# A change to a kernel

A Trainium2 kernel in raw Bass. Each change is traced through the code before it is run; then its result is given, and at the end why.

## The inputs

From the reference program:

~~~python
kernel_name = 'mk_lm_tower_d4_tok_ids1024_r4_bbac9d'
~~~

The reference program's inputs, by name, type and shape:

~~~text
x: int32 [8, 256]
L0_tok_weight: float32 [50257, 256]
L0_attn_ln1_g: float32 [256]
L0_attn_ln1_b: float32 [256]
L0_attn_ln2_g: float32 [256]
L0_attn_ln2_b: float32 [256]
L0_attn_Wr: float32 [256, 256]
L0_attn_Ww: float32 [256, 256]
L0_attn_Wk: float32 [256, 256]
L0_attn_Wv: float32 [256, 256]
L0_attn_Wo: float32 [256, 256]
L0_attn_time_decay: float32 [256]
L0_attn_time_first: float32 [256]
L0_attn_Wkey: float32 [1024, 256]
L0_attn_Wval: float32 [256, 1024]
L0_attn_Wrec: float32 [256, 256]
L0_ffn_gate_w: float32 [8, 256]
L0_ffn_w1: float32 [8, 256, 256]
L0_ffn_w2: float32 [8, 256, 256]
L0_ffn_w3: float32 [8, 256, 256]
L0_ffn_sw1: float32 [256, 256]
L0_ffn_sw2: float32 [256, 256]
L0_ffn_sw3: float32 [256, 256]
L0_ffn_expert_bias: float32 [8]
L1_attn_c_attn_w: float32 [768, 256]
L1_attn_c_attn_b: float32 [768]
L1_attn_q2l_w: float32 [32, 16]
L1_attn_q2l_b: float32 [32]
L1_attn_kv2l_w: float32 [32, 16]
L1_attn_kv2l_b: float32 [32]
L1_attn_l2o_w: float32 [16, 32]
L1_attn_l2o_b: float32 [16]
L1_attn_wqk_w: float32 [32, 32]
L1_attn_wqk_b: float32 [32]
L1_attn_cproj_w: float32 [256, 256]
L1_attn_cproj_b: float32 [256]
L1_ffn_router_w: float32 [256, 8]
L1_ffn_w_in: float32 [8, 256, 256]
L1_ffn_b_in: float32 [8, 256]
L1_ffn_w_out: float32 [8, 256, 256]
L1_ffn_b_out: float32 [8, 256]
L2_attn_Wq: float32 [256, 256]
L2_attn_bq: float32 [256]
L2_attn_Wk: float32 [256, 256]
L2_attn_bk: float32 [256]
L2_attn_Wv: float32 [256, 256]
L2_attn_bv: float32 [256]
L2_attn_Wo: float32 [256, 256]
L2_attn_bo: float32 [256]
L2_attn_idx_k: int32 [40]
L2_ffn_w_g: float32 [8, 256]
L2_ffn_c_fc: float32 [8, 256, 1024]
L2_ffn_c_proj: float32 [8, 1024, 256]
L3_attn_Wq: float32 [256, 256]
L3_attn_bq: float32 [256]
L3_attn_Wk: float32 [256, 256]
L3_attn_bk: float32 [256]
L3_attn_Wv: float32 [256, 256]
L3_attn_bv: float32 [256]
L3_attn_Wo: float32 [256, 256]
L3_attn_bo: float32 [256]
L3_attn_decay_params: float32 [16, 2]
L3_attn_mix_weights: float32 [16, 2]
L3_ffn_w_gate: float32 [1024, 256]
L3_ffn_w_up: float32 [1024, 256]
L3_ffn_w_down: float32 [256, 1024]
~~~

## The kernel

This version passes the check below. Parts that the changes do not touch are left out, as marked.

~~~python
from contextlib import ExitStack
import numpy as np
import concourse.bass as bass
from concourse import mybir
F32 = mybir.dt.float32
BF16 = mybir.dt.bfloat16
I32 = mybir.dt.int32
U32 = mybir.dt.uint32
ALU = mybir.AluOpType
ACT = mybir.ActivationFunctionType
AXX = mybir.AxisListType.X
ds = bass.ds
STAGES = 8
P = 128
D = 256
DC = D // P
B = 8
S = 256
ST = S // P
T = B * S
NT = T // P
# ... lines 22 to 69 left out
        last = pe.matmul(out, w[:, c, m0:m0 + m], xT[:, c, :], start=(c == 0), stop=(c == chunks - 1))
# ... lines 71 to 74 left out
        last = pe.matmul(out, xT[:, c, t * P:(t + 1) * P], w[:, c, :], start=(c == 0), stop=(c == chunks - 1))
# ... lines 76 to 103 left out
def embedding(nc, sh, x, table, load_next):
    BLK, QMAX, PART = 32, 31.0, 4
    NB = PART * D // BLK
    with ExitStack() as ctx, Signals(nc) as signals:
# ... lines 108 to 111 left out
        scale = sb("e_scale", [P, NB])
# ... lines 113 to 169 left out
def time_and_channel_mix(nc, sh, W, buf):
    FC = W["Wval"].shape[1]
    with ExitStack() as ctx, Signals(nc) as signals:
        sb = lambda name, shape, dt=F32: ctx.enter_context(nc.sbuf_tensor("a0_" + name, shape, dt))
        ps = lambda name, shape, dt=F32: ctx.enter_context(nc.psum_tensor("a0_" + name, shape, dt))
        sem = lambda name: signals("a0_" + name)
# ... lines 176 to 199 left out
        o_ready, key_ready, ksq_ready, rec_ready, trec_ready, val_ready = (
            sem(n) for n in ("o_ready", "key_ready", "ksq_ready", "rec_ready", "trec_ready", "val_ready"))
# ... lines 202 to 398 left out
K = 2
# ... lines 400 to 413 left out
def route(nc, sh, name, gate, kind, attn, bias=None):
    wt, attn_kind, attn_w = attn
    with ExitStack() as ctx, Signals(nc) as signals:
        sb = lambda n, shape, dt=F32: ctx.enter_context(nc.sbuf_tensor(f"{name}_{n}", shape, dt))
        ps = lambda n, shape, dt=F32: ctx.enter_context(nc.psum_tensor(f"{name}_{n}", shape, dt))
        sem = lambda n: signals(f"{name}_{n}")
        gw = sb("gw", [P, DC, E])
        bias_row = sb("bias", [P, E])
# ... lines 422 to 432 left out
        w2 = sb("w2", [P, K, NT])
# ... lines 434 to 444 left out
        w_in, var, rst, consts = sem("w_in"), sem("var"), sem("rst"), sem("consts")
# ... lines 446 to 449 left out
        with nc.Block() as block:
# ... lines 451 to 489 left out
            def _(a):
                a.drain().then_inc(xn_free, 2)
                with a.Fori(0, B // 2) as k:
                    for p in range(2):
                        a.wait_ge(turned_ready, k * 2 + p + 1)
                        a.copy(xT[p][:], turned[p][:]).then_inc(xT_ready, 1)
                        a.copy(sh.xn_all[:, ds(k * 2 * ST + p * ST, ST), :], xn[p][:]).then_inc(xn_free, 1)
# ... lines 497 to 499 left out
            def _(v):
# ... lines 501 to 521 left out
                v.wait_ge(w_in, 16 if bias is None else 32)
# ... lines 523 to 641 left out
def dispatch(g, sh, buf, sent, scaled=None, scaled_ready=None):
    for j in range(KT):
# ... lines 644 to 646 left out
        g.indirect_dma_start(out=buf, out_offset=bass.IndirectOffsetOnAxis(
            ap=sh.slot[:, j:j + 1].bitcast(U32), axis=0), in_=src, in_offset=None).then_inc(sent, 16)
# ... lines 649 to 651 left out
        if j % SCALED_GROUP == SCALED_GROUP - 1:
            v.drain().then_inc(scaled_ready, 1)
# ... lines 654 to 659 stand in the diff
        sem = lambda n: signals(f"{name}_{n}")
# ... lines 661 to 667 stand in the diff
        sg = sb("sg", [P, DC, TILE])
        hT = sb("hT", [P, DC, TILE])
# ... lines 670 to 672 left out
        p_u = [ps(f"p_u{p}", [P, DC, TILE]) for p in range(2)] if gated else None
        p_o = [ps(f"p_o{p}", [P, TB, D]) for p in range(2)]
# ... lines 675 to 696 stand in the diff
                    sp.dma_start(xin[p][:], sh.xn_all[:, ds(i * ST, ST), :]).then_inc(x_in[p], 16)
# ... lines 698 to 707 stand in the diff
                    for p in range(2):
                        load_sequence(p, p)
# ... lines 710 to 723 left out
            def _(pe):
                def turn_tile(i, k, p):
                    pe.wait_ge(x_in[p], k * 16 + 16)
# ... lines 727 to 733 stand in the diff
                    if gated:
                        for c in range(DC):
                            last = project(pe, p_u[p][:, c, :], w3[p], xT[p], c * P)
                        last.then_inc(u_ready, 1)
# ... lines 738 to 743 stand in the diff
                turn_tile(0, 0, 0)
                with pe.Fori(0, n_tiles // 2 - 1) as k:
# ... lines 746 to 750 left out
            def _(a):
                def copy_turned(i, p):
                    a.wait_ge(turned, i + 1)
                    a.copy(xT[p][:], p_t[p][:]).then_inc(xT_ready, 1)
                def store(i, p):
                    a.wait_ge(y_ready, i + 1)
                    a.dma_start(rows(obuf, i), y[p][:]).then_inc(stored[p], 16)
                def tile(i, p, first, ahead):
                    a.wait_ge(g_ready, i + 1)
                    if gated:
                        a.activation(sg[:], p_g[p][:], ACT.Silu).then_inc(sg_ready, 1)
# ... lines 762 to 768 stand in the diff
                    if not first:
                        store(i - 1, 1 - p)
                a.preload_act_table(ACT.Silu if gated else ACT.Gelu_apprx_tanh)
# ... lines 772 to 784 left out
            def _(v):
                def tile(i, k, p, reused):
                    if gated:
                        v.wait_ge(sg_ready, i + 1)
                        v.wait_ge(u_ready, i + 1)
                        v.tensor_tensor(hT[:], sg[:], p_u[p][:], ALU.mult).then_inc(h_ready, 1)
                    v.wait_ge(o_ready, i + 1)
                    if reused:
                        v.wait_ge(stored[p], k * 16)
                    if gated:
                        v.tensor_copy(y[p][:], p_o[p][:]).then_inc(y_ready, 1)
                    else:
                        v.tensor_tensor(y[p][:], p_o[p][:], bc(bo[p][:], [P, TB, D]), ALU.add).then_inc(y_ready, 1)
# ... lines 798 to 804 left out
H = 16
HD = D // H
# ... lines 807 to 876 left out
    wt.bq, wt.bk, wt.bo = sb("bq", [P, DC]), sb("bk", [P, DC]), sb("bo", [P, D])
    if kind == "latent":
        wt.bvf = sb("bvf", [P, DC])
        wt.bd_q, wt.bd_k, wt.bd_o = (sb(n, [P, 2, P]) for n in ("bd_q", "bd_k", "bd_o"))
        wt.bd_kv, wt.bd_qk = sb("bd_kv", [P, D]), sb("bd_qk", [P, P])
        wt.rot, wt.cos, wt.sin = sb("rot", [P, P]), sb("cos", [P, S]), sb("sin", [P, S])
        wt.bl_q, wt.bl_k, wt.bl_qk, wt.bl_o = (sb(n, [P, 1]) for n in ("bl_q", "bl_k", "bl_qk", "bl_o"))
        wt.bl_v = sb("bl_v", [P, LAT])
    else:
        wt.bv, wt.parity = sb("bv", [P, D]), sb("parity", [P, 2])
# ... lines 887 to 894 left out
def load_attention(sp, wt, kind, w, cleared, came):
    def load(dst, src, **how):
        sp.dma_start(dst, src, **how).then_inc(came, 16)
        loads.append(dst)
# ... lines 899 to 939 left out
def attention(nc, sh, name, kind, wt, results, shared=False, masks=None):
    latent, sparse, decayed = kind == "latent", kind == "sparse", kind == "decay"
    V = LAT if latent else HD
    CC = H * V // P
# ... lines 944 to 949 stand in the diff
        sem = lambda n: signals(f"{name}_{n}")
        stats, mv, rstd = sb("stats", [P, ST, 6]), sb("mv", [P, ST, 2]), sb("rstd", [P, ST, 1])
        xn = sb("xn", [P, ST, D])
        xT = sb("xT", [P, DC, S])
        Wq, Wk, Wv, Wo, bq, bk, bo = wt.Wq, wt.Wk, wt.Wv, wt.Wo, wt.bq, wt.bk, wt.bo
# ... lines 955 to 957 left out
        prT = [sb(f"prT{i}", [P, SW]) for i in range(2)]
# ... lines 959 to 964 left out
        A, Bk, Dk = (ps(n, [P, 2, 512]) for n in ("A", "B", "D"))
        C = ps("C", [P, 2, 512])
        halves = lambda bank: bank.rearrange("p (a s) -> p a s", a=2)
        chunks4 = lambda t: t[:].rearrange("p b (a s) -> p (b a) s", a=2)
        D0, D1, C1 = halves(Dk[:, 0, :]), halves(Dk[:, 1, :]), halves(C[:, 1, :])
        c_ps = chunks4(C)[:, 0:CC, :]
        z = {n: sem(n) for n in (
            "gathered0", "gathered1", "shared0", "shared1", "added", "var", "rst", "xn_ready", "turned", "xT_ready", "q_ps", "k_ps", "v_ps", "q_ready", "k_ready",
            "v_ready", "s_ps", "neg_ready", "exp_ready", "pT_ps", "pT_ready", "o_ps", "rden_ready", "rwide_ready", "r_ps",
            "ctx_read", "ctx_ready", "out_ps", "out_read", "consts")}
        if latent:
            qf, kf, vf = (sb(n, [P, DC, S]) for n in ("qf", "kf", "vf"))
            ql, kl, qr, t1, t2 = (sb(n, [P, 4, S]) for n in ("ql", "kl", "qr", "t1", "t2"))
            kr, qq = ([sb(f"{n}{p}", [P, 4, S]) for p in range(2)] for n in ("kr", "qq"))
            vl = [sb(f"vl{p}", [P, ST, H, LAT]) for p in range(2)]
            bvf, bd_q, bd_k, bd_kv, bd_o, bd_qk = wt.bvf, wt.bd_q, wt.bd_k, wt.bd_kv, wt.bd_o, wt.bd_qk
            rot, cos, sin = wt.rot, wt.cos, wt.sin
            bl_q, bl_k, bl_qk, bl_o, bl_v = wt.bl_q, wt.bl_k, wt.bl_qk, wt.bl_o, wt.bl_v
            mask = sb("mask", [P, SW])
            yT = sb("yT", [P, DC, S])
            z.update({n: sem(n) for n in (
                "ql_ps", "kl_ps", "vl_ps", "rq_ps", "rk_ps", "qk_ps", "vf_ready", "ql_ready",
                "kl_ready", "vl_ready", "qcos_ready", "kcos_ready", "qsin_ready", "ksin_ready", "qr_ready", "kr_ready",
                "qq_ready", "y_ps", "y_ready")})
            keys, qrows = kr, [qq, qq]
        else:
            qe, qo, kT = ([sb(f"{n}{p}", [P, DC, S]) for p in range(2)] for n in ("qe", "qo", "kT"))
# ... lines 992 to 998 stand in the diff
        if sparse:
# ... lines 1000 to 1007 left out
            headsel = sb("headsel", [H, D])
            smax, ssum = sb("smax", [P, ST, H]), sb("ssum", [P, ST, H])
            mwork, best8 = sb("mwork", [H, S]), sb("best8", [H, 8])
            mrow = [sb(f"mrow{p}", [H, S]) for p in range(2)]
# ... lines 1012 to 1015 left out
            z.update({n: sem(n) for n in (
# ... lines 1017 to 1030 left out
        with nc.Block() as block:
# ... lines 1032 to 1040 left out
            def _(g):
# ... lines 1042 to 1074 left out
                def widen(b):
                    g.wait_ge(z["rden_ready"], b + 1)
                    g.tensor_copy(rwide[:], rden[:].unsqueeze(3).broadcast_to([P, ST, H, V])).then_inc(z["rwide_ready"], 1)
                for b in range(B):
                    rstd_of(g, sh, mv, rstd, z["var"], z["rst"], b + 1)
                    if latent:
                        g.wait_ge(z["ql_ready"], b + 1)
                        g.tensor_tensor(t1[:], ql[:], bc(cos[:], [P, 4, S]), ALU.mult).then_inc(z["qcos_ready"], 1)
                        g.wait_ge(z["qcos_ready"], b + 1)
                        g.wait_ge(z["qsin_ready"], b + 1)
                        g.tensor_tensor(qr[:], t1[:], t2[:], ALU.add).then_inc(z["qr_ready"], 1)
                        g.wait_ge(z["kl_ready"], b + 1)
                        g.wait_ge(z["qr_ready"], b + 1)
                        g.tensor_tensor(t1[:], kl[:], bc(cos[:], [P, 4, S]), ALU.mult).then_inc(z["kcos_ready"], 1)
# ... lines 1089 to 1095 left out
            def _(pe):
                def scores(b, p, h):
                    c, r, odd = head_rows(h)
                    rows = slice(r, r + GROUP_ROWS)
                    for t in range(ST):
                        last = pe.matmul(A[:, h % 2, SCOL[t]:SCOL[t] + KEYS[t]], qrows[odd][p][rows, c, t * P:(t + 1) * P],
                                         keys[p][rows, c, 0:KEYS[t]], start=True, stop=True)
# ... lines 1103 to 1108 stand in the diff
                def turn_probs(b, h):
                    pe.wait_ge(z["exp_ready"], b * H + h + 1)
                    for t in range(ST):
                        for kb in range(KEYS[t] // P):
                            at = t * P if kb == 0 else S + (t * P if not latent else 0)
                            last = pe.transpose(Bk[:, h % 2, at:at + P], pr[h % 2][:, SCOL[t] + kb * P:SCOL[t] + (kb + 1) * P],
                                                sh.ident[:])
                    last.then_inc(z["pT_ps"], 1)
                def values(b, p, h):
                    pe.wait_ge(z["pT_ready"], b * H + h + 1)
                    c, r, odd = head_rows(h)
                    out = c_ps[r:r + GROUP_ROWS, c, :]
                    for kb in range(ST):
                        v_ = vl[p][:, kb, h, :] if latent else (ve, vo)[odd][p][:, kb, h // 2, :, :].rearrange("p a d -> p (a d)")
                        q0 = S - P if latent and kb else 0
                        last = pe.matmul(out[:, q0:S], v_, prT[h % 2][:, kb * S:kb * S + S - q0],
                                         start=(kb == 0 and (latent or not odd)),
                                         stop=(kb == ST - 1 and (latent or odd == 1)))
                    if h == H - 1:
                        last.then_inc(z["o_ps"], 1)
                def prepare(b, p, step):
                    if step == 4:
                        pe.wait_ge(z["xn_ready"], b + 1)
                        turn(pe, D0, xn, sh.ident[:]).then_inc(z["turned"], 1)
                        if sparse:
                            for c in range(DC):
                                for t in range(ST):
                                    last = pe.matmul(D1[:, c, 0:SAMPLES], xn[:, t, c * P:(c + 1) * P], pick[:, t, :],
                                                     start=(t == 0), stop=(t == ST - 1))
                            last.then_inc(z["xs_ps"], 1)
                    if step == 5:
                        pe.wait_ge(z["xT_ready"], b + 1)
# ... lines 1141 to 1161 stand in the diff
                                for j in range(4):
                                    blocks = stat in (bd_q, bd_k)
# ... lines 1164 to 1170 stand in the diff
                                    last = pe.matmul(Dk[:, t, c * D:(c + 1) * D], vf[:, c, t * P:(t + 1) * P], bd_kv[:],
                                                     start=True, stop=True)
                            last.then_inc(z["vl_ps"], 1)
                        return
                    if step == 7:
                        if sparse:
                            pe.wait_ge(z["xs_ready"], b + 1)
                        for t in range(ST):
                            last = project_rows(pe, D1[:, t, :], xT, Wv, t)
# ... lines 1180 to 1185 stand in the diff
                            for k in range(DC):
                                last = pe.matmul(C1[:, c, 64:65], Wv[:, k, c * P:(c + 1) * P], xsum[:, k:k + 1],
                                                 start=(k == 0), stop=(k == DC - 1))
                        last.then_inc(z["ks_ps"], 1)
                    if sparse and step in (10, 11):
                        t = step - 10
                        pe.wait_ge(z["kd_ready"], b + 1)
                        pe.wait_ge(z["v_ready"], b + 1)
                        if t:
                            pe.wait_ge(z["ss_read"], b * ST + 1)
                        else:
                            pe.wait_ge(z["k_ready"], b + 1)
# ... lines 1198 to 1202 left out
                    if sparse and step == 12:
                        pe.wait_ge(z["stand_ready"], b + 1)
                        for t in range(ST):
# ... lines 1206 to 1212 stand in the diff
                                last = pe.transpose(chunks4(Dk)[:, c, t * P:(t + 1) * P],
# ... lines 1214 to 1224 stand in the diff
                            for c in range(DC):
                                for j in range(2):
                                    last = pe.matmul(D0[:, c, :], bd_o[:, j, :], cT[:, 2 * c + j, :], start=(j == 0),
                                                     stop=(j == 1))
                            last.then_inc(z["y_ps"], 1)
                    if step == 3:
                        if latent:
                            pe.wait_ge(z["y_ready"], b + 1)
                        for t in range(ST):
                            last = project_rows(pe, (D1 if latent else C1)[:, t, :], yT if latent else cT, Wo, t)
                        last.then_inc(z["out_ps"], 1)
                def sequence(b, p, before, after):
                    for h in range(H):
# ... lines 1238 to 1254 stand in the diff
                            if h == 5 and before:
                                pe.wait_ge(z["out_read"], b)
                            prepare(b + 1, 1 - p, h)
                def first():
                    if sparse:
# ... lines 1260 to 1270 left out
            def _(a):
                def exps(b, p, h):
                    a.wait_ge(z["neg_ready"], b * H + h + 1)
                    for t in range(ST):
                        cols = slice(SCOL[t], SCOL[t] + KEYS[t])
                        src = sm[h % 2][:, cols] if latent or decayed else A[:, h % 2, cols]
                        a.activation(pr[h % 2][:, cols], src, ACT.Exp, bias=negmax[:, h, t:t + 1],
                                     accum_out=rsum[p][:, t, h:h + 1])
                    a.drain().then_inc(z["exp_ready"], 1)
                def copy_turned(b, h):
                    a.wait_ge(z["pT_ps"], b * H + h + 1)
                    a.copy(prT[h % 2][:], Bk[:, h % 2, 0:SW]).then_inc(z["pT_ready"], 1)
                def prepare(b, p, step):
                    if step == 4:
                        a.wait_ge(z["turned"], b + 1)
                        if sparse:
                            for c in range(DC):
                                a.activation(xT[:, c, :], D0[:, c, :], ACT.Identity, accum_out=xsum[:, c:c + 1])
                            a.drain().then_inc(z["xT_ready"], 1)
                            a.wait_ge(z["xs_ps"], b + 1)
                            a.copy(xsT[:], D1[:, :, 0:SAMPLES]).then_inc(z["xs_ready"], 1)
                        else:
# ... lines 1293 to 1318 stand in the diff
                                                    scale=float(HD) ** -0.5)
                        last.then_inc(z["q_ready"], 1)
                    if step == 6:
                        a.wait_ge(z["k_ps"], b + 1)
                        for c in range(DC):
                            last = a.activation(kT[p][:, c, :], D0[:, c, :], ACT.Identity, bias=bk[:, c:c + 1])
                        last.then_inc(z["k_ready"], 1)
                    if sparse and step == 8:
                        a.wait_ge(z["ks_ps"], b + 1)
                        for c in range(DC):
                            a.activation(ksT[:, c, :], C1[:, c, 0:SAMPLES], ACT.Identity, bias=bk[:, c:c + 1])
                            a.activation(meanT[p][:, 0, c:c + 1], C1[:, c, 64:65], ACT.Identity, bias=bvc[:, c:c + 1],
                                         scale=1.0 / S)
                        a.drain().then_inc(z["ks_ready"], 1)
                def tail(b, p, step):
                    if step == 0:
                        a.wait_ge(z["o_ps"], b + 1)
                        a.copy(ctx_raw[:], c_ps).then_inc(z["ctx_read"], 1)
                    if latent and step == 2:
                        a.wait_ge(z["y_ps"], b + 1)
                        a.activation(yT[:], D0, ACT.Identity, bias=bl_o[:, 0:1]).then_inc(z["y_ready"], 1)
                def sequence(b, p, before, after):
                    for h in range(H):
                        if h + 1 < H:
# ... lines 1343 to 1349 stand in the diff
                        if after:
                            prepare(b + 1, 1 - p, h)
                def first():
                    if not latent:
                        a.wait_ge(z["bqp_ready"], 1)
# ... lines 1355 to 1362 left out
            def _(v):
                def row_max(b, h):
                    v.wait_ge(z["s_ps"], b * H + h + 1)
# ... lines 1366 to 1373 left out
                    if latent:
                        for t in range(ST):
                            v.tensor_reduce(negmax[:, h, t:t + 1], src[:, SCOL[t]:SCOL[t] + KEYS[t]], AXX, ALU.max, negate=True)
                        v.drain().then_inc(z["neg_ready"], 1)
                    else:
                        v.tensor_reduce(negmax[:, h, :], src.rearrange("p (t k) -> p t k", t=ST), AXX, ALU.max,
                                        negate=True).then_inc(z["neg_ready"], 1)
                def copy_turned(b, h):
                    v.wait_ge(z["pT_ps"], b * H + h + 1)
                    v.tensor_copy(prT[h % 2][:], Bk[:, h % 2, 0:SW]).then_inc(z["pT_ready"], 1)
                def sum_samples(b, t):
                    v.wait_ge(z["ss_ps"], b * ST + t + 1)
                    for c in range(DC):
                        bank = (Dk[:, 0, :], C[:, 1, :])[c] if t == 0 else (Dk[:, 1, :], Dk[:, 0, :])[c]
                        src = bank[:, 0:8 * SAMPLES].rearrange("p (h u) -> p h u", u=SAMPLES)
# ... lines 1389 to 1407 left out
                def prepare(b, p, step):
# ... lines 1409 to 1419 left out
                    if step == 3:
                        v.wait_ge(z["rst"], b + 1)
                        for t in range(ST):
                            v.tensor_scalar(xn[:, t, :], sh.h[:, ds(b * ST + t, 1), :], mv[:, t, 0:1], rstd[:, t, 0:1],
                                            ALU.subtract, ALU.mult)
                        v.drain().then_inc(z["xn_ready"], 1)
# ... lines 1426 to 1447 stand in the diff
                            for t in range(ST):
                                v.tensor_tensor(dst[:, t, :, i, :], D1[:, t, :].rearrange("p (n a d) -> p n a d", a=2, d=HD)[:, :, i, :],
                                                bv[:].rearrange("p (n a d) -> p n a d", a=2, d=HD)[:, :, i, :], ALU.add)
                        v.drain().then_inc(z["v_ready"], 1)
                    if sparse:
# ... lines 1453 to 1474 left out
                        if step == 15:
                            v.tensor_scalar(mrow[p][:], mwork[:], NEG, None, ALU.is_equal)
                            v.drain().then_inc(z["rows_ready"], 1)
                def reciprocals(b, p):
                    v.wait_ge(z["exp_ready"], b * H + H)
                    v.reciprocal(rden[:], rsum[p][:]).then_inc(z["rden_ready"], 1)
                def tail(b, p, step):
                    if step == 1:
                        if sparse:
                            v.wait_ge(z["kept_ps"], b + 1)
# ... lines 1485 to 1487 left out
                        v.wait_ge(z["r_ps"], b + 1)
# ... lines 1489 to 1500 left out
                def sequence(b, p, before, after):
                    for h in range(H):
                        if h + 1 < H:
                            row_max(b, h + 1)
                        elif after:
# ... lines 1506 to 1512 stand in the diff
                        if after:
                            prepare(b + 1, 1 - p, h)
                def first():
                    if latent:
                        v.wait_ge(z["consts"], 1)
                    else:
# ... lines 1519 to 1524 left out
                        v.drain().then_inc(z["bqp_ready"], 1)
# ... lines 1526 to 1545 left out
def capacity_experts(nc, sh, buf, obuf, c_fc, c_proj, masks, decay_params, mix_weights):
# ... lines 1547 to 1552 left out
    with ExitStack() as ctx, Signals(nc) as signals:
        sb = lambda n, shape, dt=F32: ctx.enter_context(nc.sbuf_tensor("x2_" + n, shape, dt))
        ps = lambda n, shape, dt=F32: ctx.enter_context(nc.psum_tensor("x2_" + n, shape, dt))
        sem = lambda n: signals("x2_" + n)
# ... lines 1557 to 1566 left out
        x_in, wf_in, wp_in, stored = ([sem(f"{n}{p}") for p in range(2)] for n in ("x_in", "wf_in", "wp_in", "stored"))
        turned, xT_ready, g_ready, relu_ready, h_ready, o_ready, y_ready = (
            sem(n) for n in ("turned", "xT_ready", "g_ready", "relu_ready", "h_ready", "o_ready", "y_ready"))
        sent = sem("sent")
        decays = DecayMasks(nc, ctx, signals, masks, decay_params, mix_weights)
        rows = lambda m, e: m[ds(e * CAP, CAP), :].rearrange("(p t) d -> p t d", t=CB)
        with nc.Block() as block:
            @block.sync
            def _(sp):
                def load_x(e, p):
                    sp.dma_start(xin[p][:], rows(buf, e)).then_inc(x_in[p], 16)
                def load(e, p):
                    sp.dma_start(wf[p][:].rearrange("p c n -> p (c n)"), c_fc[ds(e, 1), :, :].rearrange("a p n -> (a p) n")
                                 ).then_inc(wf_in[p], 16)
                    sp.dma_start(wp[p][:].rearrange("p c n -> p (c n)"), c_proj[ds(e, 1), :, :].rearrange("a p n -> (a p) n")
                                 ).then_inc(wp_in[p], 16)
# ... lines 1583 to 1588 left out
                with sp.Fori(1, E // 2) as k:
                    for p in range(2):
                        sp.wait_ge(turned, k * 2 + (p - 1))
                        load_x(k * 2 + p, p)
                        sp.wait_ge(o_ready, k * (2 * CB) + (p - 1) * CB)
# ... lines 1594 to 1599 left out
            def _(pe):
# ... lines 1601 to 1607 left out
                def expert(e, k, p, ahead):
# ... lines 1609 to 1620 left out
                    pe.wait_ge(h_ready, e * GROUPS + GROUPS)
                    pe.wait_ge(wp_in[p], k * 16 + 16)
                    for t in range(CB):
                        if t >= 2:
                            pe.wait_ge(y_ready, e * CB + t - 1)
# ... lines 1626 to 1628 left out
                        last.then_inc(o_ready, 1)
# ... lines 1630 to 1636 left out
            def _(a):
                def copy_turned(e, p):
# ... lines 1639 to 1641 left out
                    a.copy(xT[p][:, :, 4 * P:CAP], p_t[DC][:, 0:DC, :]).then_inc(xT_ready, 1)
                def store(e, p):
                    a.wait_ge(y_ready, e * CB + CB)
                    a.dma_start(rows(obuf, e), y[p][:]).then_inc(stored[p], 16)
                def expert(e, p, first, ahead):
                    for n in range(GROUPS):
                        a.wait_ge(g_ready, e * GROUPS + n + 1)
                        if n >= GB:
                            a.wait_ge(h_ready, e * GROUPS + n - GB + 1)
# ... lines 1651 to 1668 left out
            def _(v):
                def expert(e, k, p, reused):
                    for n in range(GROUPS):
                        f, half = n // 2, n % 2
                        v.wait_ge(relu_ready, e * GROUPS + n + 1)
                        v.tensor_tensor(hT[:, f, half * HALF:(half + 1) * HALF], r[n % GB][:], r[n % GB][:], ALU.mult
                                        ).then_inc(h_ready, 1)
                    if reused:
                        v.wait_ge(stored[p], k * 16)
                    for t in range(CB):
                        v.wait_ge(o_ready, e * CB + t + 1)
                        v.tensor_copy(y[p][:, t, :], p_o[t % 2][:]).then_inc(y_ready, 1)
# ... lines 1681 to 1686 left out
def quantised_ffn(nc, sh, w_gate, w_up, w_down):
# ... lines 1688 to 1693 left out
    with ExitStack() as ctx, Signals(nc) as signals:
        sb = lambda n, shape, dt=F32: ctx.enter_context(nc.sbuf_tensor("q_" + n, shape, dt))
        ps = lambda n, shape, dt=F32: ctx.enter_context(nc.psum_tensor("q_" + n, shape, dt))
        sem = lambda n: signals("q_" + n)
# ... lines 1698 to 1715 left out
        w_in, asum_ready, wsum_ready, var, rst, halves_set = (
            sem(n) for n in ("w_in", "asum_ready", "wsum_ready", "var", "rst", "halves_set"))
        wq_ready, xq_ready, turned, xT_ready, g_ready, u_ready, sg_ready, bank_free, pq_ready, pT_ps, pT_ready, d_ready = (
# ... lines 1719 to 1729 left out
        with nc.Block() as block:
# ... lines 1731 to 1741 left out
            def _(pe):
# ... lines 1743 to 1763 left out
                def step(n, p, ahead):
# ... lines 1765 to 1770 left out
                    pe.wait_ge(pT_ready, n + 1)
# ... lines 1772 to 1777 left out
            def _(a):
# ... lines 1779 to 1784 left out
                def gated(n, p):
# ... lines 1786 to 1791 left out
                def step(n, p, ahead):
                    if ahead:
                        gated(n + 1, 1 - p)
                    a.wait_ge(pT_ps, n + 1)
                    a.copy(pqT[p][:], p_T[p][:]).then_inc(pT_ready, 1)
                blocks(a, lambda: gated(0, 0), step)
            @block.vector
            def _(v):
# ... lines 1800 to 1821 left out
                v.wait_ge(w_in, 48)
# ... lines 1823 to 1841 left out
                def levels(n, p):
                    for i in range(HALVES):
                        half = sg[p][:, i * HALF:(i + 1) * HALF]
                        v.wait_ge(sg_ready, n * HALVES + i + 1)
                        v.wait_ge(u_ready, n * HALVES + i + 1)
# ... lines 1847 to 1922 left out
def _chunked(*mats):
    parts = [m.reshape(m.shape[0], -1, 128, m.shape[2]).transpose(0, 2, 1, 3).reshape(m.shape[0], 128, -1)
             for m in mats]
    return np.ascontiguousarray(np.concatenate(parts, axis=2))
def kernel(**inputs):
# ... lines 1928 to 1936 left out
        arrays[name] = np.ascontiguousarray(turned(a[name]))
    arrays["L0_ffn_experts"] = _chunked(*(turned(np.concatenate([a[f"L0_ffn_w{m}"], a[f"L0_ffn_sw{m}"][None]]))
# ... lines 1939 to 1945 stand in the diff
    angle = (np.arange(S, dtype=np.float32)[None, :]
             * (1.0 / 10000.0 ** (2.0 * pair / LAT)).astype(np.float32)[:, None]).astype(np.float32)
# ... lines 1948 to 1961 left out
~~~

## The check

Each version is built for the chip and then run in the instruction-level simulator with its race detector on. The run must end, and the outputs must be finite and agree with the reference within bounds. A version can fail by a data race, a semaphore race, a deadlock, NaN or inf, wrong values, a read of memory that it has not written, or a refusal by the build. The simulator fills memory that was never written with NaN and refuses most reads of bytes that still belong to an earlier tile. The race detector takes semaphore waits and drains, with what follows from them, as order. Queue order serves between TensorE's matmuls and transposes, except in the row-tile case below; on another engine it does not order a compute instruction's write after an earlier compute instruction's read, whatever the distance. It also counts as data races, when nothing orders them, two engines on one PSUM bank and 32-partition quadrant, reads included; two matmuls from different row tiles of one tiling mode into one bank and quadrant; and two Pool instructions in which different Q7 cores both read or both write the same 16 partitions, the cores being counted from each operand's start partition. A wait on an engine's compute instruction covers its earlier compute instructions. Most reads of SBUF or PSUM bytes last written under another tensor's name are refused, padding included.

## Change 1, to the kernel above

~~~diff
--- before.py
+++ after.py
@@ -654,6 +654,7 @@
 def expert_tiles(nc, sh, name, buf, obuf, wts, n_tiles, gated, b_out=None):
     NM = 3 if gated else 2
     WCOLS = wts.shape[2]
+    W2 = WCOLS - DC * D
     with ExitStack() as ctx, Signals(nc) as signals:
         sb = lambda n, shape, dt=F32: ctx.enter_context(nc.sbuf_tensor(f"{name}_{n}", shape, dt))
         ps = lambda n, shape, dt=F32: ctx.enter_context(nc.psum_tensor(f"{name}_{n}", shape, dt))
@@ -661,7 +662,7 @@
         wbuf = [sb(f"w{p}", [P, WCOLS]) for p in range(2)]
         w1 = [w[:, 0:DC * D].rearrange("p (c n) -> p c n", c=DC) for w in wbuf]
         w3 = [w[:, DC * D:2 * DC * D].rearrange("p (c n) -> p c n", c=DC) for w in wbuf]
-        w2 = [w[:, (NM - 1) * DC * D:NM * DC * D].rearrange("p (c n) -> p c n", c=DC) for w in wbuf]
+        w2 = [w[:, W2:WCOLS].rearrange("p (c n) -> p c n", c=DC) for w in wbuf]
         bo = [sb(f"bo{p}", [P, D]) for p in range(2)] if not gated else None
         xin = [sb(f"xin{p}", [P, TB, D]) for p in range(2)]
         xT = [sb(f"xT{p}", [P, DC, TILE]) for p in range(2)]
@@ -675,22 +676,26 @@
         scaled = sb("scaled", [P, KT, D]) if gated else None
         scaled_ready, sent = sem("scaled_ready"), sem("sent")
         x_in = [sem(f"x_in{p}") for p in range(2)]
-        w_in = [sem(f"w_in{p}") for p in range(2)]
+        w_in, w2_in = ([sem(f"{n}{p}") for p in range(2)] for n in ("w_in", "w2_in"))
         stored = [sem(f"stored{p}") for p in range(2)]
         turned, xT_ready, g_ready, u_ready, sg_ready, h_ready, o_ready, y_ready, bank_free = (
             sem(n) for n in ("turned", "xT_ready", "g_ready", "u_ready", "sg_ready", "h_ready", "o_ready", "y_ready",
                              "bank_free"))
         rows = lambda m, i: m[ds(i * TILE, TILE), :].rearrange("(p t) d -> p t d", t=TB)
-        W_DMAS = 1 if gated else 2
+        W2_DMAS = 1 if gated else 2
         with nc.Block() as block:
             @block.sync
             def _(sp):
-                def load(i, p):
+                def load(i, p, before_w2=None):
                     e = sp.value_load(sh.tile_expert[0:1, ds(i, 1)], min_val=0, max_val=wts.shape[0] - 1)
-                    sp.dma_start(wbuf[p][:], wts[ds(e, 1), :, :].rearrange("a p n -> (a p) n")).then_inc(w_in[p], 16)
+                    matrices = wts[ds(e, 1), :, :].rearrange("a p n -> (a p) n")
+                    sp.dma_start(wbuf[p][:, 0:W2], matrices[:, 0:W2]).then_inc(w_in[p], 16)
+                    if before_w2:
+                        before_w2()
+                    sp.dma_start(wbuf[p][:, W2:WCOLS], matrices[:, W2:WCOLS]).then_inc(w2_in[p], 16)
                     if not gated:
                         sp.dma_start(bo[p][:], b_out[ds(e, 1), :].rearrange("a n -> (a n)").partition_broadcast(P)
-                                     ).then_inc(w_in[p], 16)
+                                     ).then_inc(w2_in[p], 16)
                 def load_x(i, p):
                     sp.dma_start(xin[p][:], rows(buf, i)).then_inc(x_in[p], 16)
                 def load_sequence(i, p):
@@ -698,10 +703,12 @@
                 def reload(k, p, rows_of):
                     sp.wait_ge(turned, k * 2 + (p - 1))
                     rows_of(k * 2 + p, p)
-                    sp.wait_ge(o_ready, k * 2 + (p - 1))
-                    if not gated:
-                        sp.wait_ge(y_ready, k * 2 + (p - 1))
-                    load(k * 2 + p, p)
+                    sp.wait_ge(u_ready if gated else h_ready, k * 2 + (p - 1))
+                    def used():
+                        sp.wait_ge(o_ready, k * 2 + (p - 1))
+                        if not gated:
+                            sp.wait_ge(y_ready, k * 2 + (p - 1))
+                    load(k * 2 + p, p, used)
                 for p in range(2):
                     load(p, p)
                 if gated:
@@ -727,7 +734,7 @@
                     turn(pe, p_t[p], xin[p], sh.ident[:]).then_inc(turned, 1)
                 def tile(i, k, p, ahead):
                     pe.wait_ge(xT_ready, i + 1)
-                    pe.wait_ge(w_in[p], k * (16 * W_DMAS) + 16 * W_DMAS)
+                    pe.wait_ge(w_in[p], k * 16 + 16)
                     for c in range(DC):
                         last = project(pe, p_g[p][:, c, :], w1[p], xT[p], c * P)
                     last.then_inc(g_ready, 1)
@@ -738,6 +745,7 @@
                     if ahead:
                         turn_tile(i + 1, k + p, 1 - p)
                     pe.wait_ge(h_ready, i + 1)
+                    pe.wait_ge(w2_in[p], k * (16 * W2_DMAS) + 16 * W2_DMAS)
                     for t in range(TB):
                         last = project_rows(pe, p_o[p][:, t, :], hT, w2[p], t)
                     last.then_inc(o_ready, 1)
@@ -762,7 +770,7 @@
                     else:
                         for c in range(DC):
                             last = a.activation(hT[:, c, :], p_g[p][:, c, :], ACT.Gelu_apprx_tanh,
-                                                bias=wbuf[p][:, 4 * D + c:4 * D + c + 1])
+                                                bias=wbuf[p][:, W2 - DC + c:W2 - DC + c + 1])
                         last.then_inc(h_ready, 1)
                     if ahead:
                         copy_turned(i + 1, 1 - p)
@@ -944,6 +952,7 @@
     KEYS = [P * (t + 1) if latent else S for t in range(ST)]
     SCOL = [sum(KEYS[:t]) for t in range(ST)]
     SW = sum(KEYS)
+    ACT_COPIES = [not sparse or h >= 7 for h in range(H)]
     with ExitStack() as ctx, Signals(nc) as signals:
         sb = lambda n, shape, dt=F32: ctx.enter_context(nc.sbuf_tensor(f"{name}_{n}", shape, dt))
         ps = lambda n, shape, dt=F32: ctx.enter_context(nc.psum_tensor(f"{name}_{n}", shape, dt))
@@ -992,7 +1001,7 @@
             ve, vo = ([sb(f"{n}{p}", [P, ST, H // 2, 2, HD]) for p in range(2)] for n in ("ve", "vo"))
             bv, parity = wt.bv, wt.parity
             bqp = sb("bqp", [P, 2, DC])
-            z.update({n: sem(n) for n in ("bqp_ready",)})
+            z.update({n: sem(n) for n in ("bqp_ready", "qo_ready")})
             keys, qrows = kT, [qe, qo]
         if latent or decayed:
             sm = [sb(f"sm{i}", [P, SW]) for i in range(2)]
@@ -1103,6 +1112,8 @@
                     last.then_inc(z["s_ps"], 1)
                 def first_scores(b, p):
                     pe.wait_ge(z["qq_ready" if latent else "q_ready"], b + 1)
+                    if not latent:
+                        pe.wait_ge(z["qo_ready"], b + 1)
                     pe.wait_ge(z["kr_ready" if latent else "k_ready"], b + 1)
                     pe.wait_ge(z["vl_ready" if latent else "v_ready"], b + 1)
                     scores(b, p, 0)
@@ -1141,21 +1152,21 @@
                         for c in range(DC):
                             last = project(pe, (D1 if latent else C1)[:, c, :], Wq, xT, c * P)
                         last.then_inc(z["q_ps"], 1)
-                    if step == 6:
+                    if step == (5 if latent else 6):
                         for c in range(DC):
                             last = project(pe, D0[:, c, :], Wk, xT, c * P)
                         last.then_inc(z["k_ps"], 1)
                     if latent:
                         whole = chunks4(Dk)
-                        if step == 7:
+                        if step == 6:
                             pe.wait_ge(z["q_ready"], b + 1)
                             for c in range(DC):
                                 last = project(pe, D1[:, c, :], Wv, xT, c * P)
                             last.then_inc(z["v_ps"], 1)
                         for at, src, stat, ready, done in (
-                                (8, qf, bd_q, ("k_ready", "vf_ready"), "ql_ps"), (9, kf, bd_k, ("ql_ready",), "kl_ps"),
-                                (11, ql, rot, ("vl_ready",), "rq_ps"), (12, kl, rot, ("qsin_ready",), "rk_ps"),
-                                (13, qr, bd_qk, ("qr_ready", "ksin_ready"), "qk_ps")):
+                                (7, qf, bd_q, ("k_ready", "vf_ready"), "ql_ps"), (8, kf, bd_k, ("ql_ready",), "kl_ps"),
+                                (10, ql, rot, ("vl_ready",), "rq_ps"), (11, kl, rot, ("qsin_ready",), "rk_ps"),
+                                (12, qr, bd_qk, ("qr_ready", "ksin_ready"), "qk_ps")):
                             if step == at:
                                 for n in ready:
                                     pe.wait_ge(z[n], b + 1)
@@ -1164,7 +1175,7 @@
                                     last = pe.matmul(whole[:, j, :], stat[:, j % 2, :] if blocks else stat[:],
                                                      src[:, j // 2 if blocks else j, :], start=True, stop=True)
                                 last.then_inc(z[done], 1)
-                        if step == 10:
+                        if step == 9:
                             pe.wait_ge(z["kl_ready"], b + 1)
                             for t in range(ST):
                                 for c in range(DC):
@@ -1180,6 +1191,7 @@
                         last.then_inc(z["v_ps"], 1)
                     if sparse and step == 8:
                         pe.wait_ge(z["q_ready"], b + 1)
+                        pe.wait_ge(z["qo_ready"], b + 1)
                         for c in range(DC):
                             project(pe, C1[:, c, 0:SAMPLES], Wk, xsT, c * P)
                         for c in range(DC):
@@ -1206,7 +1218,12 @@
                             last = pe.transpose(D1[0:H, 0, t * P:(t + 1) * P], smax[:, t, :], sh.ident[:])
                         last.then_inc(z["m_ps"], 1)
                 def tail(b, p, step):
-                    if step == 0:
+                    if sparse and step == 0:
+                        pe.wait_ge(z["rows_ready"], b + 1)
+                        for c in range(DC):
+                            last = pe.matmul(D1[:, c, :], headsel[:, c * P:(c + 1) * P], mrow[p][:], start=True, stop=True)
+                        last.then_inc(z["kept_ps"], 1)
+                    if step == 1:
                         pe.wait_ge(z["rwide_ready"], b + 1)
                         for t in range(ST):
                             for c in range(CC):
@@ -1214,11 +1231,6 @@
                                                     rwide[:, t, :, :].rearrange("p h v -> p (h v)")[:, c * P:(c + 1) * P],
                                                     sh.ident[:])
                         last.then_inc(z["r_ps"], 1)
-                        if sparse:
-                            pe.wait_ge(z["rows_ready"], b + 1)
-                            for c in range(DC):
-                                last = pe.matmul(D1[:, c, :], headsel[:, c * P:(c + 1) * P], mrow[p][:], start=True, stop=True)
-                            last.then_inc(z["kept_ps"], 1)
                     if step == 2:
                         pe.wait_ge(z["ctx_ready"], b + 1)
                         if latent:
@@ -1238,17 +1250,16 @@
                         turn_probs(b, h)
                         if h + 2 < H:
                             scores(b, p, h + 2)
-                        elif after:
-                            if h + 2 == H:
-                                first_scores(b + 1, 1 - p)
-                            else:
-                                scores(b + 1, 1 - p, 1)
                         if h >= 1:
                             if h == 1 and before:
                                 pe.wait_ge(z["ctx_read"], b)
                             values(b, p, h - 1)
                         elif before:
                             values(b - 1, 1 - p, H - 1)
+                        if after and h + 2 == H:
+                            first_scores(b + 1, 1 - p)
+                        elif after and h + 2 > H:
+                            scores(b + 1, 1 - p, 1)
                         if before:
                             tail(b - 1, 1 - p, h)
                         if after:
@@ -1293,26 +1304,25 @@
                             a.copy(xT[:], D0).then_inc(z["xT_ready"], 1)
                     if latent:
                         for at, dst, src, bias, came, done in (
-                                (5, qf, D1, bq, "q_ps", "q_ready"), (6, kf, D0, bk, "k_ps", "k_ready"),
-                                (7, vf, D1, bvf, "v_ps", "vf_ready")):
+                                (5, qf, D1, bq, "q_ps", "q_ready"), (5, kf, D0, bk, "k_ps", "k_ready"),
+                                (6, vf, D1, bvf, "v_ps", "vf_ready")):
                             if step == at:
                                 a.wait_ge(z[came], b + 1)
                                 for c in range(DC):
                                     last = a.activation(dst[:, c, :], src[:, c, :], ACT.Identity, bias=bias[:, c:c + 1])
                                 last.then_inc(z[done], 1)
                         for at, dst, bias, came, done in (
-                                (8, ql, bl_q, "ql_ps", "ql_ready"), (9, kl, bl_k, "kl_ps", "kl_ready"),
-                                (13, qq[p], bl_qk, "qk_ps", "qq_ready")):
+                                (7, ql, bl_q, "ql_ps", "ql_ready"), (8, kl, bl_k, "kl_ps", "kl_ready"),
+                                (12, qq[p], bl_qk, "qk_ps", "qq_ready")):
                             if step == at:
                                 a.wait_ge(z[came], b + 1)
                                 a.activation(dst[:], chunks4(Dk), ACT.Identity, bias=bias[:, 0:1]).then_inc(z[done], 1)
                         return
                     if step == 5:
                         a.wait_ge(z["q_ps"], b + 1)
-                        for i, q in enumerate((qe[p], qo[p])):
-                            for c in range(DC):
-                                last = a.activation(q[:, c, :], C1[:, c, :], ACT.Identity, bias=bqp[:, i, c:c + 1],
-                                                    scale=parity[:, i:i + 1])
+                        for c in range(DC):
+                            last = a.activation(qe[p][:, c, :], C1[:, c, :], ACT.Identity, bias=bqp[:, 0, c:c + 1],
+                                                scale=parity[:, 0:1])
                         if sparse:
                             for c in range(DC):
                                 last = a.activation(qs[:, c, :], C1[:, c, :], ACT.Identity, bias=bqs[:, c:c + 1],
@@ -1343,7 +1353,7 @@
                             exps(b, p, h + 1)
                         elif after:
                             exps(b + 1, 1 - p, 0)
-                        if latent or decayed:
+                        if ACT_COPIES[h]:
                             copy_turned(b, h)
                         if before:
                             tail(b - 1, 1 - p, h)
@@ -1426,22 +1436,28 @@
                         v.tensor_tensor(sh.h[:, ds(b * ST, ST), :], sh.h[:, ds(b * ST, ST), :], bc(bo[:], [P, ST, D]), ALU.add)
                         v.drain()
                     if latent:
-                        if step == 10:
+                        if step == 9:
                             v.wait_ge(z["vl_ps"], b + 1)
                             v.tensor_tensor(vl[p][:].rearrange("p t h l -> p (t h) l"),
                                             Dk[:].rearrange("p a (h l) -> p (a h) l", l=LAT),
                                             bc(bl_v[:], [P, ST * H, LAT]), ALU.add).then_inc(z["vl_ready"], 1)
-                        if step == 11:
+                        if step == 10:
                             v.wait_ge(z["rq_ps"], b + 1)
                             v.tensor_tensor(t2[:], chunks4(Dk), bc(sin[:], [P, 4, S]), ALU.mult).then_inc(z["qsin_ready"], 1)
-                        if step == 12:
+                        if step == 11:
                             v.wait_ge(z["rk_ps"], b + 1)
                             v.tensor_tensor(kr[p][:], chunks4(Dk), bc(sin[:], [P, 4, S]), ALU.mult).then_inc(z["ksin_ready"], 1)
                             v.drain()
-                        if step == 13:
+                        if step == 12:
                             v.wait_ge(z["kcos_ready"], b + 1)
                             v.tensor_tensor(kr[p][:], kr[p][:], t1[:], ALU.add).then_inc(z["kr_ready"], 1)
                         return
+                    if step == 6:
+                        v.wait_ge(z["q_ready"], b + 1)
+                        for c in range(DC):
+                            last = v.tensor_scalar(qo[p][:, c, :], C1[:, c, :], parity[:, 1:2], bqp[:, 1, c:c + 1],
+                                                   ALU.mult, ALU.add)
+                        last.then_inc(z["qo_ready"], 1)
                     if step == 7:
                         v.wait_ge(z["v_ps"], b + 1)
                         for i, dst in enumerate((ve[p], vo[p])):
@@ -1506,7 +1522,7 @@
                             row_max(b + 1, 0)
                         if h == H - 1:
                             reciprocals(b, p)
-                        if sparse:
+                        if not ACT_COPIES[h]:
                             copy_turned(b, h)
                         if before:
                             tail(b - 1, 1 - p, h)
@@ -1939,7 +1955,7 @@
                                           for m in (1, 3, 2)))
     b_in = a["L1_ffn_b_in"].reshape(E, DC, P).transpose(0, 2, 1)
     arrays["L1_ffn_experts"] = np.ascontiguousarray(np.concatenate(
-        [_chunked(a["L1_ffn_w_in"], a["L1_ffn_w_out"]), b_in], axis=2))
+        [_chunked(a["L1_ffn_w_in"]), b_in, _chunked(a["L1_ffn_w_out"])], axis=2))
     arrays["L2_ffn_c_fc"] = _chunked(a["L2_ffn_c_fc"])
     arrays["L2_ffn_c_proj"] = _chunked(a["L2_ffn_c_proj"])
     pair = np.arange(P) % LAT // 2
~~~

### Trace

1. Hunks in order.
- `expert_tiles`: `W2 = WCOLS - DC*D`, and `w2` becomes the view `[W2:WCOLS]`. New semaphores `w2_in[p]`; `W2_DMAS`. The weight load is split in two, with a callback between the halves. `reload` waits on `u_ready` or `h_ready` first, then `o_ready` (and `y_ready`). The PE waits on `w_in`, later on `w2_in`. The bias column becomes `W2 - DC + c`.
- `attention`: `ACT_COPIES`. New semaphore `qo_ready`, waited on in `first_scores` and at sparse step 8. Latent steps move one earlier on PE, ACT and DVE (bank pairs D and buffers ql, kl, qr, vl, kr, qq). The kept matmul moves alone to tail step 0 (D1), the reciprocal transposes to tail step 1. `first_scores` and `scores(b+1,..,1)` move after `values`. `qo` moves from ACT step 5 to DVE step 6 (C1). `copy_turned` is divided between ACT and DVE by `ACT_COPIES[h]` (prT, Bk, `pT_ready`).
- Host: `L1_ffn_experts` is packed as w_in, b_in, w_out.

2. Column layout. Ungated: WCOLS = 512 + 2 + 512 = 1026, so W2 = 514. w1 is 0:512, the bias is at W2-2 = 512 and 513, w2 is 514:1026. The host order `_chunked(w_in), b_in, _chunked(w_out)` gives exactly that. Gated: WCOLS = 1536, W2 = 1024, as before. The ungated `w3` view 512:1024 is built but used only under `if gated`. The layout holds.

3. Can the first half of a reload land on weights in use? Tile 2 (k=1, p=0) waits `u_ready` or `h_ready` >= 1. Gated: the u matmuls of tile 0 follow its g matmuls on PE, so both w1 and w3 are read. Ungated: `h_ready` comes from the last Gelu, which read the bias and had waited on `g_ready`. The second half waits `o_ready >= 1`, and `y_ready >= 1` for `bo`. Tile 3 waits for 2 in each. The last trip has the same form.

4. Semaphore counts. `w_in[p]` gets 16 per load, and PE waits k*16+16. `w2_in[p]` gets 16 gated or 32 ungated, and PE waits for the whole sum: 32 at k=0, 64 at k=1. A second load on each is issued only after the PE used the first. DVE reads `bo` after `o_ready`, which follows the PE's wait on `w2_in`. For deadlock: SP at tile 2 needs only tile 0's `turned`, u/h and o (and `y_ready` when ungated), for which loads are already issued, and tile 1's data came in the prologue. No cycle appears.

5. Latent shift. Step 5: PE puts q in D1 and k in D0 after `xT_ready`, which ends ACT's read of D0. Step 6: v goes in D1 after `q_ready`. Step 7 waits `k_ready` and `vf_ready` before filling both banks. Steps 8, 9, 10, 11, 12 wait `ql_ready`, `kl_ready`, `vl_ready`, `qsin_ready`, then `qr_ready` with `ksin_ready`. Each reader has moved to the same step as its producer. `qq_ready` comes at step 12, ahead of `first_scores` at h=14.

6. `qo` on DVE. `v.tensor_scalar(qo.., C1.., parity[:,1:2], bqp[:,1,c:c+1], mult, add)` has one PSUM tensor and two fp32 pointer scalars, so it is legal. It equals scale*in + bias. ACT's reads of C1 end with `q_ready`, which DVE waits on, so no two engines share that bank. Sparse step 8 rewrites C1 only after `qo_ready`; `first_scores` waits on it for the decay kind too. The load of `parity`, and the wait for it, lie in unprinted lines of `load_attention`.

7. Kept at tail step 0. It writes D1. For b, the PE has just passed `exp_ready` for head 0, which follows DVE's `row_max(b,0)` at h=15 and so DVE's preparation steps through 14. The next D1 write, step 4, waits `xn_ready`, after DVE's tail step 1. With CC = 2 the reciprocal transposes use bank 0 only. For latent, r_ps at PE h=1 still meets DVE's tail step 1, and `ctx_ready` precedes PE step 2. No cycle.

8. The divided `copy_turned`. Sparse: heads 0 to 6 on DVE, 7 to 15 on ACT, both incrementing `pT_ready`. `values(b,p,h)` waits `pT_ready >= b*H + h + 1`, a plain count. Question at the handover 6 to 7: can ACT's copy of head 7 supply the increment meant for DVE's head 6? ACT at h=7 runs `exps(b,p,8)` first, which waits `neg_ready` for head 8. DVE gives that in `row_max(b,8)` at h=7, after its `copy_turned(b,6)` at h=6. So copy 6 precedes copy 7, and this handover is ordered by `a.wait_ge(z["neg_ready"], b * H + h + 1)`.

9. The other handover: ACT's head 15 of sequence b, then DVE's head 0 of b+1. Take b=0. ACT at h=15 runs `exps(1,..,0)`, giving `exp_ready` = 17, and only then `copy_turned(0,15)`. PE at h=15: `turn_probs(0,15)` (`pT_ps` = 16), `values(0,..,14)` (`pT_ready >= 15`), `scores(1,..,1)`. PE next, sequence 1, h=0: `turn_probs(1,0)` waits only `exp_ready >= 17`, which ACT signals before copy 15; `pT_ps` becomes 17. `scores(1,..,2)` follows, then `values(0,..,15)` waits `pT_ready >= 16`.

DVE at h=15: `row_max(1,0)`, `reciprocals`, preparation 15, then sequence 1: `row_max(1,1)`, then `copy_turned(1,0)` waiting `pT_ps >= 17`. Does any of this follow ACT's copy 15? `row_max(1,1)` needs `s_ps` from `scores(1,..,1)`, issued before any wait for 16. `reciprocals` needs `exp_ready` 16. `pT_ps` 17 needs `exp_ready` 17, which precedes copy 15. None does.

10. The consequence. With `pT_ready` at 15, two increments are outstanding with no order between them: ACT's for (0,15) and DVE's for (1,0). Either can make it 16, which is the count `values(0,..,15)` waits for. If DVE's comes first, PE reads `prT[1]` while ACT is still writing it. On time ACT usually wins, as PE has still to transpose, but nothing enforces that. Before the change one engine gave every sparse increment in its own order. The Trainium skill's architecture page says engines run in parallel and synchronise only through semaphores, so ACT and DVE program order do not combine.

11. Rest of the same hunk. `prT[1]` is rewritten for (1,1) only after `turn_probs(1,1)`, which follows `values(0,15)` on PE. Bk slots 0 and 1 are separate 2 KiB banks, so ACT on slot 1 and DVE on slot 0 do not collide. Decay and latent have all copies on ACT, hence one incrementer.

12. Weighing. The expert split, the latent shift and the `qo` move all close. The fault is in the sparse layer at each sequence boundary: one wait can be met by increments of two unordered engines. The unsafe read of `prT[1]` follows from the same missing order. Values would likely still be right on the simulated timing. The race detector is expected to report the semaphore first, since the ambiguous wait precedes the read.

Verdict before the run: it fails with a semaphore race (chance of passing: 6 in 100).

### Result

The version failed with a semaphore race.

~~~text
SemaphoreRace: DVE (I-7143) increments semaphore 121:a2_pT_ready from 16 to 17 and is not ordered after PE (I-5693)'s wait for it >= 16, which can be met by Activation (I-6529) (incremented it to 16) and also by this update: on hardware the wait may pass after either.
~~~

## Trying a fix

Steps 9 and 10 found it: DVE's 16 to 17 on `a2_pT_ready` is head 0 of sequence 1; Activation's increment to 16 is head 15. DVE's head-0 copy must follow Activation's last; step 8's handover already holds, so only the sequence boundary needs a wait.

~~~diff
--- before.py
+++ after.py
@@ -1524,4 +1524,6 @@
                             reciprocals(b, p)
                         if not ACT_COPIES[h]:
+                            if h == 0 and before:
+                                v.wait_ge(z["pT_ready"], b * H)
                             copy_turned(b, h)
                         if before:
~~~

DVE's increment to 17 now follows the one to 16 that PE's wait counts, so only Activation can supply the sixteenth. The new wait closes no cycle: Activation's head-15 copy needs `row_max(b + 1, 0)` and `turn_probs(b, 15)`, both ahead of the wait. `before` spares the first sequence. The remaining risk is a second fault hidden behind this one, in the moved kept matmul or the `qo` handover; both look ordered in the printed code. Chance of passing: 87 in 100.

The patched version passed the check.

The pass confirms that ordering the sequence boundary was enough, and no second fault showed; the patched version was not run on a chip. The patch cures the fault and keeps the split of copies. It gives up one overlap: DVE's head-0 copy can no longer run beside Activation's head-15 copy. One `pT_ready` for each slot of `prT` would be another place to mend. No run tested the moved kept matmul or the `qo` handover alone.

## Why change 1 failed

The rule that decides the case comes from the check: an increment that a wait did not count, but that could also meet it, must be ordered after that wait, or after the increments that it counted. The Trainium skill's architecture page supports it, since engines synchronise only through semaphores.

Before the change DVE made every sparse copy, so one engine gave all the increments in order.

On a chip. A chip could be harmed too, since PE might read a half-written `prT[1]`.

The trace in hindsight. Steps 9 and 10 decided it, by following the copies across the sequence boundary. Step 8 rightly closes the 6 to 7 handover through `neg_ready`, and the patched version adds nothing there.

Step 7 holds with b as the running sequence, whose h=0 calls `tail(b - 1, 1 - p, h)`: `exp_ready` for its head 0 follows `row_max(b,0)`, which DVE runs at h=15 of the sequence before. The conclusion about D1 stands.

The result settles the doubt in step 12 about what is reported first. Step 6 rested on left-out lines for the load of `parity`.

To carry over. When work that increments one counting semaphore is divided between two engines, check each handover, the one from the last trip to the next first included: where a wait counts the earlier engine's increment but could also be met by the later engine's, the later engine's increment must be ordered after the earlier engine's, or after that wait.
